# A change to a kernel

A Trainium2 kernel in Tile for eight cores. Each change is traced through the code before it is run; then its result is given, and at the end why.

## The inputs

From the reference program:

~~~python
kernel_name = 'mk_perceiver_d1_seqx_r2_d1a2cd'
~~~

The reference program's inputs, by name, type and shape, before any split over the cores:

~~~text
x: bfloat16 [8, 128, 512]
ctx_1024: bfloat16 [8, 2048, 512]
L0_xattn_Wq: bfloat16 [512, 512]
L0_xattn_Wk: bfloat16 [512, 512]
L0_xattn_Wv: bfloat16 [512, 512]
L0_xattn_Wo: bfloat16 [512, 512]
L0_attn_key: bfloat16 [1024, 2, 512]
L0_attn_value: bfloat16 [1024, 2, 512]
L0_attn_in_w: bfloat16 [1536, 512]
L0_attn_in_b: bfloat16 [1536]
L0_attn_out_w: bfloat16 [512, 512]
L0_attn_out_b: bfloat16 [512]
L0_ffn_router_w: bfloat16 [8, 512]
L0_ffn_w1: bfloat16 [8, 512, 2048]
L0_ffn_w2: bfloat16 [8, 2048, 512]
~~~

## The kernel

This version passes the check below.

~~~python
from concourse import mybir
import concourse.bass as bass
from concourse.masks import make_identity
from concourse.kernels.custom_comms.mesh import (
    tile_mesh_allgather_device,
    tile_mesh_einops_device,
)
G8 = [list(range(8))]
BF = mybir.dt.bfloat16
F32 = mybir.dt.float32
F16 = mybir.dt.float16
I32 = mybir.dt.int32
U32 = mybir.dt.uint32
AF = mybir.ActivationFunctionType
OP = mybir.AluOpType
AX = mybir.AxisListType
CORES = ("core_a", "core_b", "hbm")
RND = 1536.0
EPS = 1e-5
SUM_MAX = 2.0**40
CAP = 321
ISQ = 1.0 / (32.0 ** 0.5)
SLOTS = [(0, 128), (128, 128), (256, 65)]
def input_shard_spec():
    return {
        "x": (CORES, None, None),
        "ctx_1024": (CORES, None, None),
        "L0_ffn_w1": (CORES, None, None),
        "L0_ffn_w2": (CORES, None, None),
    }
PIECES = [(0, 256), (256, 256)]
SUMS = {5: 0, 7: 1, 9: 2, 11: 3, 13: 4, 14: 5}
PLAN = [
    ([], [(2, (0, 1)), (2, (2, 3))], []),
    ([], [(3, (0, 1)), (3, (2, 3))], [0]),
    ([2], [(4, (0, 1))], []),
    ([3], [(6, (0,))], [1, 2]),
    ([4], [(4, (2, 3))], []),
    ([5], [], [3, 4]),
    ([6], [(5, (0, 1))], []),
    ([7], [], [5, 6]),
    ([8], [(5, (2, 3))], []),
    ([9], [(6, (1,))], [7, 8]),
    ([10], [(6, (2, 3))], []),
    ([11], [], [9, 10]),
    ([12], [(7, (0, 1))], []),
    ([], [(7, (2, 3))], [11, 12]),
    ([13, 14], [], []),
    ([15], [], [13, 14]),
]
def layer_norm(nc, sb, x, out, cst, tag, parts=1):
    w = 512 // parts
    st = sb.tile([128, parts, 6], F32, name="ln_st_" + tag)
    mv = sb.tile([128, 2], F32, name="ln_mv_" + tag)
    lv = sb.tile([128, 1], F32, name="ln_lv_" + tag)
    rs = sb.tile([128, 1], F32, name="ln_rs_" + tag)
    for i in range(parts):
        nc.vector.bn_stats(st[:, i, :], x[:, i * w : (i + 1) * w])
    nc.vector.bn_aggr(mv[:], st[:])
    nc.scalar.activation(lv[:], mv[:, 1:2], AF.Ln, bias=cst["eps"][:])
    nc.scalar.activation(rs[:], lv[:], AF.Exp, scale=-0.5)
    nc.vector.tensor_scalar(out=out, in0=x, scalar1=mv[:, 0:1], scalar2=rs[:], op0=OP.subtract, op1=OP.mult)
def all_max(tc, sb, m, cols, tag):
    nc = tc.nc
    n, k = m.shape[1], len(cols)
    ag = sb.tile([128, 8, n], F32, name="gm_ag_" + tag)
    tile_mesh_allgather_device(tc, ag[:], m[:], "R p f -> S p R f", replica_groups=G8)
    mr = sb.tile([128, k], F32, name="gm_mr_" + tag)
    for i, (a, b) in enumerate(cols):
        nc.vector.tensor_reduce(out=mr[:, i : i + 1], in_=ag[:, :, a:b], op=OP.max, axis=AX.XY)
    g = sb.tile([128, k], F32, name="gm_" + tag)
    nc.gpsimd.partition_all_reduce(g[:], mr[:], 128, bass.bass_isa.ReduceOp.max)
    return g, ag
def keep_warm(nc, ps_tile, cst, n):
    for _ in range(n):
        nc.tensor.matmul(ps_tile, lhsT=cst["warm"][:, 0:128], rhs=cst["warm"][:, 0:128], start=True, stop=True, skip_group_check=True)
def constants(nc, cp):
    c = {}
    nc.scalar.preload_act_table_set("natural_log_exp_and_others")
    c["warm"] = cp.tile([128, 512], BF, name="warm")
    nc.vector.memset(c["warm"][:], 0.0)
    c["identf"] = cp.tile([128, 128], F32, name="identf")
    make_identity(nc, c["identf"][:])
    c["eps"] = cp.tile([128, 1], F32, name="eps")
    nc.vector.memset(c["eps"][:], EPS)
    c["rnd"] = cp.tile([128, 1], F32, name="rnd")
    nc.vector.memset(c["rnd"][:], RND)
    c["ones32"] = cp.tile([128, 32], BF, name="ones32")
    nc.vector.memset(c["ones32"][:], 1.0)
    c["ones1"] = cp.tile([1, 128], BF, name="ones1")
    nc.vector.memset(c["ones1"][:], 1.0)
    c["one8"] = cp.tile([128, 8], F32, name="one8")
    nc.vector.memset(c["one8"][:], 1.0)
    c["ident"] = cp.tile([128, 128], BF, name="ident")
    nc.vector.tensor_copy(c["ident"][:], c["identf"][:])
    c["ones128"] = cp.tile([128, 128], F32, name="ones128")
    nc.gpsimd.memset(c["ones128"][:], 1.0)
    c["mask_i"] = cp.tile([128, 128], I32, name="mask_i")
    nc.gpsimd.iota(c["mask_i"][:], pattern=[[-1, 128]], base=128, channel_multiplier=1)
    c["keyrow"] = cp.tile([128, 128], F32, name="keyrow")
    nc.gpsimd.iota(c["keyrow"][:], pattern=[[4, 4], [16, 8], [1, 4]], base=0, channel_multiplier=0, allow_small_or_imprecise_dtypes=True)
    c["slot"] = cp.tile([128, CAP], BF, name="slotiota")
    nc.gpsimd.iota(c["slot"][:], pattern=[[1, CAP]], base=-160, channel_multiplier=0, allow_small_or_imprecise_dtypes=True)
    c["two"] = cp.tile([128, 8], F32, name="two")
    nc.vector.memset(c["two"][:], 3e38)
    c["iota8"] = cp.tile([128, 8], F32, name="iota8")
    nc.gpsimd.iota(c["iota8"][:], pattern=[[1, 8]], base=0, channel_multiplier=0, allow_small_or_imprecise_dtypes=True)
    return c
def late_constants(nc, cp, c):
    mi = c["mask_i"]
    nc.vector.tensor_single_scalar(out=mi[:], in_=mi[:], scalar=3, op=OP.bitwise_and)
    mf = cp.tile([128, 128], F32, name="mask_f")
    nc.vector.tensor_copy(mf[:], mi[:])
    c["mk"] = cp.tile([128, 128], BF, name="mk")
    c["mq"] = cp.tile([128, 128], BF, name="mq")
    nc.vector.memset(c["mk"][:], 0.0)
    nc.vector.memset(c["mq"][:], 0.0)
    nc.vector.tensor_scalar(out=c["mk"][0:4, :], in0=mf[0:4, :], scalar1=0.0, scalar2=None, op0=OP.is_equal)
    nc.vector.tensor_scalar(out=c["mq"][0:4, :], in0=mf[0:4, :], scalar1=0.0, scalar2=1e30, op0=OP.is_equal, op1=OP.mult)
    nc.vector.memset(c["mk"][32:33, :], 1.0)
    nc.vector.memset(c["mq"][32:33, :], -1e30)
    kr = c["keyrow"]
    kd = cp.tile([128, 128], F32, name="keydiag")
    nc.vector.tensor_mul(kd[:], kr[:], c["identf"][:])
    kc = cp.tile([128, 1], F32, name="keycol")
    nc.vector.reduce_sum(kc[:], kd[:], axis=AX.X)
    c["before"] = cp.tile([128, 128], BF, name="before")
    nc.vector.tensor_scalar(out=c["before"][:], in0=kr[:], scalar1=kc[:], scalar2=None, op0=OP.is_gt)
def load_my_weights(nc, ins, t, sb, pid):
    t["wn"] = sb.tile([128, 2, 512], BF, name="wn")
    in_w, out_w = ins["L0_attn_in_w"], ins["L0_attn_out_w"]
    nc.sync.dma_start(out=t["wn"][:, 0, :], in_=in_w[bass.ds(pid * 128, 128), :])
    nc.sync.dma_start(out=t["wn"][0:64, 1, :], in_=in_w[bass.ds(pid * 64 + 1024, 64), :])
    nc.sync.dma_start(out=t["wn"][64:128, 1, :], in_=out_w[bass.ds(pid * 64, 64), :])
def load_inputs(tc, ins, kp, sb, pid):
    nc = tc.nc
    t = {}
    def plain(name, shape, src, pool, eng=nc.sync):
        t[name] = pool.tile(shape, BF, name=name)
        eng.dma_start(out=t[name][:], in_=src)
    def trans(name, src, rows, parts, pool):
        t[name] = pool.tile([128, 4, rows], BF, name=name)
        n = rows // parts
        for i in range(parts):
            nc.sync.dma_start_transpose(out=t[name][:, :, i * n : (i + 1) * n], in_=src[i * n : (i + 1) * n, :])
    ctx = ins["ctx_1024"][0]
    plain("x", [128, 512], ins["x"][0], kp, nc.scalar)
    trans("WkT0", ins["L0_xattn_Wk"][0:256, :], 256, 1, sb)
    trans("ctxT0", ctx[0:256, :], 256, 1, sb)
    trans("WkT1", ins["L0_xattn_Wk"][256:512, :], 256, 1, sb)
    trans("ctxT1", ctx[256:512, :], 256, 1, sb)
    trans("WvT", ins["L0_xattn_Wv"][:, :], 512, 1, sb)
    trans("WqT", ins["L0_xattn_Wq"][:, :], 512, 1, sb)
    for c in range(2, 8):
        trans("ctxT%d" % c, ctx[256 * c : 256 * c + 256, :], 256, 1, sb)
        if c == 3:
            load_my_weights(nc, ins, t, sb, pid)
    trans("WoT", ins["L0_xattn_Wo"][:, :], 512, 1, sb)
    plain("rw", [8, 512], ins["L0_ffn_router_w"][:, :], kp)
    plain("ib", [1, 1536], ins["L0_attn_in_b"][:].unsqueeze(0), kp)
    plain("ob", [1, 512], ins["L0_attn_out_b"][:].unsqueeze(0), kp)
    t["w1"] = kp.tile([128, 4, 2048], BF, name="w1")
    t["w2"] = kp.tile([128, 16, 512], BF, name="w2")
    t["w1_src"] = ins["L0_ffn_w1"][0].rearrange("(k p) f -> p k f", p=128)
    t["w2_src"] = ins["L0_ffn_w2"][0].rearrange("(k p) f -> p k f", p=128)
    return t
def cross_attention(tc, t, kp, sb, ps, cst, x1, ext, safe):
    nc = tc.nc
    W = Weights(tc, t, kp, sb, ps, cst)
    KT = [sb.tile([128, 4, 256], BF, name="KT%d" % c) for c in range(8)]
    V = [sb.tile([128, 512], BF, name="V%d" % i) for i in range(16)]
    QT = sb.tile([128, 4, 128], BF, name="QT")
    O = ps.tile([128, 4, 128], F32, name="O")
    PT, A = {}, {}
    mark = sb.tile([128, 1], F32, name="mark")
    rwT = kp.tile([128, 4, 8], BF, name="rwT")
    xn = sb.tile([128, 512], BF, name="xn")
    layer_norm(nc, sb, t["x"][:], xn[:], cst, "a")
    def k_group(c, gs):
        p = ps.tile([128, 512], F32, name="pk", tag="pj", bufs=2)
        for i, g in enumerate(gs):
            for e in range(4):
                nc.tensor.matmul(p[:, i * 256 : (i + 1) * 256], lhsT=t["WkT%d" % (g // 2)][:, e, g % 2 * 128 : g % 2 * 128 + 128], rhs=t["ctxT%d" % c][:, e, :], start=(e == 0), stop=(e == 3))
        nc.vector.tensor_copy(KT[c][:, gs[0] : gs[-1] + 1, :], p[:, 0 : 256 * len(gs)].rearrange("p (g k) -> p g k", g=len(gs)))
    def v_group(i):
        p = ps.tile([128, 512], F32, name="pv", tag="pj", bufs=2)
        o = (i % 2) * 128
        for e in range(4):
            nc.tensor.matmul(p[:], lhsT=t["ctxT%d" % (i // 2)][:, e, o : o + 128], rhs=t["WvT"][:, e, :], start=(e == 0), stop=(e == 3))
        nc.vector.tensor_copy(V[i][:], p[:])
    def scores(i):
        S = ps.tile([128, 4, 512], F32, name="S", tag="S")
        o = (i % 2) * 128
        for g in range(4):
            for j in range(4):
                r = slice(32 * j, 32 * j + 32)
                nc.tensor.matmul(S[:, j, g * 128 : (g + 1) * 128], lhsT=KT[i // 2][r, g, o : o + 128], rhs=QT[r, g, :], start=True, stop=True)
        P = sb.tile([128, 4, 512], BF, name="P", bufs=6)
        nc.scalar.activation(P[:], S[:], AF.Exp, scale=ISQ)
        PT[i] = P
        if i % 2 and i < 12:
            A[i // 2] = sb.tile([128, 4, 512], BF, name="A", tag="A", bufs=3)
            nc.gpsimd.tensor_tensor(out=A[i // 2][:], in0=PT[i - 1][:], in1=P[:], op=OP.add)
    def router():
        prw = ps.tile([128, 4, 8], BF, name="prw", tag="pj", bufs=2)
        for e in range(4):
            nc.tensor.transpose(prw[:, e, :], t["rw"][:, e * 128 : (e + 1) * 128], cst["ident"][0:8, 0:8])
        nc.vector.tensor_copy(rwT[:], prw[:])
    def row_sum(src, first, last):
        for j in range(4):
            nc.tensor.matmul(den[32 * j : 32 * j + 32, :], lhsT=cst["ones32"][:], rhs=src[:, j, :], start=first, stop=last, skip_group_check=True)
    def av(i):
        P = PT[i]
        for g in range(4):
            for j in range(4):
                h = g * 4 + j
                nc.tensor.matmul(O[32 * j : 32 * j + 32, g, :], lhsT=V[i][:, 32 * h : 32 * h + 32], rhs=P[:, j, g * 128 : (g + 1) * 128],
                                 start=(i == 0 and g == 0), stop=(i == 15), skip_group_check=True)
        if 12 <= i < 15:
            row_sum(P, False, False)
        if i in SUMS:
            row_sum(A[SUMS[i]], i == 5, False)
    wp = ps.tile([128, 512], F32, name="wp", tag="pj", bufs=2)
    for i in range(10):
        nc.tensor.matmul(wp[:], lhsT=cst["warm"][:, 0:128], rhs=cst["warm"][:], start=True, stop=True)
    k_group(0, (0, 1))
    k_group(0, (2, 3))
    pt = ps.tile([128, 4, 128], BF, name="pt_a", tag="pj", bufs=2)
    for e in range(4):
        nc.tensor.transpose(pt[:, e, :], xn[:, e * 128 : (e + 1) * 128], cst["ident"][:])
    xnT = sb.tile([128, 4, 128], BF, name="xnT")
    nc.vector.tensor_copy(xnT[:], pt[:])
    k_group(1, (0, 1))
    k_group(1, (2, 3))
    v_group(0)
    pq = ps.tile([128, 4, 128], F32, name="pq", tag="pj", bufs=2)
    for g in range(4):
        for e in range(4):
            nc.tensor.matmul(pq[:, g, :], lhsT=t["WqT"][:, e, g * 128 : (g + 1) * 128], rhs=xnT[:, e, :], start=(e == 0), stop=(e == 3))
    nc.vector.tensor_copy(QT[:], pq[:])
    v_group(1)
    OT = sb.tile([128, 4, 128], BF, name="OT")
    if safe:
        exact_attention(nc, t, sb, ps, cst, KT, V, QT, O, k_group, v_group, W, router)
        nc.vector.tensor_copy(OT[:], O[:])
        nc.vector.memset(ext[:], 1.0)
    else:
        den = ps.tile([128, 512], F32, name="den")
        for i in range(16):
            if i == 3:
                W.max_send()
            scores(i)
            if i == 7:
                W.max_spread()
            if i == 9:
                W.quantise()
            vs, ks, avs = PLAN[i]
            if i >= 13:
                for c, gs in ks:
                    k_group(c, gs)
            if i == 15:
                for n in vs:
                    v_group(n)
            for n in avs:
                av(n)
            if i < 15:
                for n in vs:
                    v_group(n)
            if i < 13:
                for c, gs in ks:
                    k_group(c, gs)
            if i == 8:
                W.max_receive()
            if i == 10:
                router()
            if i == 11:
                W.finish()
                nc.gpsimd.partition_all_reduce(mark[:], cst["eps"][:], 128, bass.bass_isa.ReduceOp.max)
        row_sum(PT[15], False, True)
        av(15)
        wp = ps.tile([128, 4, 512], F32, name="wp2", tag="S")
        keep_warm(nc, wp[:, 0, 0:128], cst, 30)
        lden = sb.tile([128, 512], F32, name="lden")
        rden = sb.tile([128, 512], F32, name="rden")
        nc.scalar.activation(lden[:], den[:], AF.Ln)
        nc.scalar.activation(rden[:], lden[:], AF.Exp, scale=-1.0)
        nc.vector.tensor_copy(mark[:], lden[:, 0:1])
        nc.vector.tensor_reduce(out=ext[:, 0:1], in_=den[:], op=OP.max, axis=AX.X)
        for k in range(2):
            gs = slice(2 * k, 2 * k + 2)
            nc.vector.tensor_tensor(out=OT[:, gs, :], in0=O[:, gs, :], in1=rden[:, 256 * k : 256 * k + 256].rearrange("p (g q) -> p g q", g=2), op=OP.mult)
        nc.vector.tensor_reduce(out=ext[:, 1:2], in_=den[:], op=OP.min, axis=AX.X)
    po = [ps.tile([128, 256], F32, name="po%d" % k, tag="pj", bufs=2) for k in range(2)]
    for gs in ((0, 1), (2, 3)):
        for k in range(2):
            for g in gs:
                nc.tensor.matmul(po[k][:], lhsT=OT[:, g, :], rhs=t["WoT"][:, g, 256 * k : 256 * k + 256], start=(g == 0), stop=(g == 3))
    if not safe:
        keep_warm(nc, wp[:, 0, 0:128], cst, 14)
    for k in range(2):
        h = slice(256 * k, 256 * k + 256)
        nc.vector.tensor_tensor(out=x1[:, h], in0=po[k][:], in1=t["x"][:, h], op=OP.add)
    return rwT, W
def exact_attention(nc, t, sb, ps, cst, KT, V, QT, O, k_group, v_group, W, router):
    for c in range(2, 8):
        k_group(c, (0, 1))
        k_group(c, (2, 3))
    for i in range(2, 16):
        v_group(i)
    router()
    W.max_send()
    W.max_spread()
    W.max_receive()
    W.quantise()
    W.finish()
    for g in range(4):
        for j in range(4):
            h, r = 4 * g + j, slice(32 * j, 32 * j + 32)
            S = ps.tile([128, 4, 512], F32, name="S_rows", tag="S")
            for c in range(8):
                nc.tensor.matmul(S[:, c // 2, c % 2 * 256 : c % 2 * 256 + 256], lhsT=QT[r, g, :], rhs=KT[c][r, g, :], start=(c % 2 == 0), stop=True, skip_group_check=True)
            mx = sb.tile([128, 1], F32, name="row_max", bufs=2)
            nc.vector.tensor_reduce(out=mx[:], in_=S[:], op=OP.max, axis=AX.XY)
            nm = sb.tile([128, 1], F32, name="row_nmax", bufs=2)
            nc.vector.tensor_scalar(out=nm[:], in0=mx[:], scalar1=-ISQ, scalar2=None, op0=OP.mult)
            P = sb.tile([128, 4, 512], BF, name="P", bufs=6)
            dn = sb.tile([128, 1], F32, name="row_den", bufs=2)
            nc.scalar.activation(P[:], S[:], AF.Exp, bias=nm[:], scale=ISQ, accum_out=dn[:])
            rd = sb.tile([128, 1], F32, name="row_rden", bufs=2)
            nc.vector.reciprocal(rd[:], dn[:])
            Pn = sb.tile([128, 4, 512], BF, name="P_rows", tag="A", bufs=3)
            nc.vector.tensor_scalar(out=Pn[:], in0=P[:], scalar1=rd[:], scalar2=None, op0=OP.mult)
            PT = sb.tile([128, 16, 128], BF, name="PT_rows", bufs=2)
            for a in range(4):
                pt = ps.tile([128, 4, 128], BF, name="pt_rows", tag="pj", bufs=2)
                for b in range(4):
                    nc.tensor.transpose(pt[:, b, :], Pn[:, a, b * 128 : (b + 1) * 128], cst["ident"][:])
                nc.vector.tensor_copy(PT[:, 4 * a : 4 * a + 4, :], pt[:])
            for i in range(16):
                nc.tensor.matmul(O[32 * j : 32 * j + 32, g, :], lhsT=V[i][:, 32 * h : 32 * h + 32], rhs=PT[:, i, :], start=(i == 0 and g == 0), stop=(i == 15), skip_group_check=True)
class Weights:
    def __init__(self, tc, t, kp, sb, ps, cst):
        self.tc, self.t, self.kp, self.sb, self.ps, self.cst = tc, t, kp, sb, ps, cst
        nc = tc.nc
        self.ws = kp.tile([128, 2], F32, name="ws")
        self.wi = kp.tile([128, 2], F32, name="wi")
        self.ws8 = kp.tile([128, 1], F32, name="ws8")
        self.wq = kp.tile([128, 8, 4, 256], BF, name="wq")
        self.brow = kp.tile([1, 1536], BF, name="brow")
    def max_send(self):
        nc, sb, t = self.tc.nc, self.sb, self.t
        wm = sb.tile([128, 2], F32, name="wm")
        for a in range(2):
            nc.vector.tensor_reduce(out=wm[:, a : a + 1], in_=t["wn"][:, a, :], op=OP.max, axis=AX.X, apply_absolute_value=True)
        ag = sb.tile([128, 8, 2], F32, name="wm_ag")
        last = ["WkT0", "WkT1", "WqT", "WvT", "WoT"] + ["ctxT%d" % c for c in range(8)]
        for k, name in enumerate(last):
            nc.gpsimd.tensor_copy(ag[:, k // 2, k % 2 : k % 2 + 1], t[name][:, 3, -1:])
        tile_mesh_allgather_device(self.tc, ag[:], wm[:], "R p f -> S p R f", replica_groups=G8)
        self.ag = ag
    def max_spread(self):
        nc, sb, ag, t = self.tc.nc, self.sb, self.ag, self.t
        mr = sb.tile([128, 2], F32, name="wm_mr")
        nc.vector.tensor_reduce(out=mr[:], in_=ag[:].rearrange("p r f -> p f r"), op=OP.max, axis=AX.X)
        dg = sb.tile([128, 2, 128], F32, name="wm_dg")
        for a in range(2):
            nc.scalar.activation(dg[:, a, :], self.cst["identf"][:], AF.Identity, scale=mr[:, a : a + 1])
        self.dg = dg
        for w in ("w1", "w2"):
            nc.scalar.copy(t[w][:, 0, 0:2], mr[:])
            nc.sync.dma_start(out=t[w][:], in_=t[w + "_src"])
    def max_receive(self):
        nc, sb, dg = self.tc.nc, self.sb, self.dg
        pb = self.ps.tile([128, 256], F32, name="wm_pb", tag="pj", bufs=2)
        nc.tensor.matmul(pb[:], lhsT=self.cst["ones128"][:], rhs=dg[:].rearrange("p a q -> p (a q)"), start=True, stop=True)
        mx = sb.tile([128, 2], F32, name="wm_mx")
        nc.vector.tensor_reduce(out=mx[:, 0:1], in_=pb[:, 0:192], op=OP.max, axis=AX.X)
        nc.vector.tensor_reduce(out=mx[:, 1:2], in_=pb[:, 192:256], op=OP.max, axis=AX.X)
        nc.vector.tensor_scalar(out=self.ws[:], in0=mx[:], scalar1=1.0 / 127.0, scalar2=1e-8, op0=OP.mult, op1=OP.max)
        nc.vector.reciprocal(self.wi[:], self.ws[:])
        nc.vector.tensor_scalar(out=self.ws8[:], in0=self.ws[:, 0:1], scalar1=1e8, scalar2=None, op0=OP.mult)
    def quantise(self):
        nc, sb, t = self.tc.nc, self.sb, self.t
        pt = self.ps.tile([128, 4, 2, 128], BF, name="wq_pt", tag="pj", bufs=2)
        for a in range(2):
            for e in range(4):
                nc.tensor.transpose(pt[:, e, a, :], t["wn"][:, a, e * 128 : (e + 1) * 128], self.cst["ident"][:])
        h = sb.tile([128, 4, 256], F16, name="wq_h")
        pv = pt[:].rearrange("p e a i -> p e (a i)")
        for a, b, k in ((0, 192, 0), (192, 256, 1)):
            nc.vector.tensor_scalar(out=h[:, :, a:b], in0=pv[:, :, a:b], scalar1=self.wi[:, k : k + 1], scalar2=RND, op0=OP.mult, op1=OP.add)
        self.mine = sb.tile([128, 1024], BF, name="wq_mine")
        nc.vector.tensor_scalar(out=self.mine[:], in0=h[:].rearrange("p e i -> p (e i)"), scalar1=RND + 127.0, scalar2=RND, op0=OP.min, op1=OP.subtract)
        nc.gpsimd.tensor_scalar(out=self.brow[:], in0=t["ib"][:], scalar1=self.wi[0:1, 0:1], scalar2=None, op0=OP.mult)
    def finish(self):
        tile_mesh_allgather_device(self.tc, self.wq[:].rearrange("p r e i -> p r (e i)"), self.mine[:], "R p f -> S p R f", replica_groups=G8)
    def block(self, w, e, g):
        return self.wq[:, 4 * w + g, e, 0:128]
    def whole(self, w, e):
        return self.wq[:, :, e, 64 * w : 64 * w + 64]
def self_attention(tc, t, W, sb, ps, cst, y1, x2, ext, flag):
    nc = tc.nc
    ws, ws8, brow = W.ws, W.ws8, W.brow
    def tiny(name, dt=F32, n=1):
        return sb.tile([128, n], dt, name=name)
    wt = ps.tile([128, 2, 512], F32, name="wt", tag="SH0")
    k1 = ps.tile([128, 2, 512], F32, name="k1", tag="SH1")
    warm = lambda n: keep_warm(nc, wt[:, 0, 0:128], cst, n)
    m1 = tiny("m1", n=5)
    PX = [ps.tile([128, 512], F32, name="px%d" % w, tag="px%d" % w) for w in range(3)]
    halves = [PX[1][:, 0:256], k1[:, 0, 0:256]]
    block = lambda w, g: PX[0][:, g * 128 : g * 128 + 128] if w == 0 else halves[g // 2][:, g % 2 * 128 : g % 2 * 128 + 128]
    warm(8)
    nc.tensor.matmul(PX[2][:], lhsT=cst["ones1"][:], rhs=brow[:, 1024:1536], start=True, stop=False)
    for w in range(2):
        for g in range(4):
            f0 = w * 512 + g * 128
            nc.tensor.matmul(block(w, g), lhsT=brow[:, f0 : f0 + 128], rhs=cst["ones1"][:], start=(g == 0 or 2 * w == g), stop=False, skip_group_check=True)
    warm(4)
    xn = sb.tile([128, 512], BF, name="xn2")
    layer_norm(nc, sb, y1[:], xn[:], cst, "b")
    pt = ps.tile([128, 4, 128], BF, name="pt_b", tag="tiny")
    for e in range(4):
        nc.tensor.transpose(pt[:, e, :], xn[:, e * 128 : (e + 1) * 128], cst["ident"][:])
    warm(6)
    xnT = sb.tile([128, 4, 128], BF, name="xnT2")
    nc.vector.tensor_copy(xnT[:], pt[:])
    nc.vector.reciprocal(ext[:, 1:2], ext[:, 1:2])
    good = tiny("good")
    nc.vector.tensor_scalar(out=good[:], in0=ext[:, 0:1], scalar1=ext[:, 1:2], scalar2=SUM_MAX, op0=OP.max, op1=OP.is_le)
    nc.vector.tensor_scalar(out=m1[:, 4:5], in0=good[:], scalar1=-1.0, scalar2=1.0, op0=OP.mult, op1=OP.add)
    for e in range(4):
        nc.tensor.matmul(PX[2][:], lhsT=xnT[:, e, :], rhs=W.whole(2, e), start=False, stop=(e == 3))
    nc.vector.tensor_reduce(out=m1[:, 3:4], in_=PX[2][:], op=OP.max, axis=AX.X, apply_absolute_value=True)
    for w in range(2):
        for g in range(4):
            for e in range(4):
                nc.tensor.matmul(block(w, g), lhsT=W.block(w, e, g), rhs=xnT[:, e, :], start=False, stop=(e == 3), skip_group_check=True)
            if w == 1 and g % 2:
                nc.vector.tensor_reduce(out=m1[:, 1 + g // 2 : 2 + g // 2], in_=halves[g // 2], op=OP.max, axis=AX.X, apply_absolute_value=True)
        if w == 0:
            nc.vector.tensor_reduce(out=m1[:, 0:1], in_=PX[0][:], op=OP.max, axis=AX.X, apply_absolute_value=True)
    warm(20)
    gm1, ag1 = all_max(tc, sb, m1, [(0, 4), (0, 1)], "1")
    g1, g1q = gm1[:, 0:1], gm1[:, 1:2]
    warm(36)
    rg = tiny("rg")
    nc.vector.reciprocal(rg[:], g1)
    r = tiny("r")
    nc.vector.tensor_scalar(out=r[:], in0=rg[:], scalar1=127.0, scalar2=ws8[:], op0=OP.mult, op1=OP.min)
    X16 = [sb.tile([128, 512], F16, name="X16_%d" % w) for w in range(3)]
    XI = [sb.tile([128, 512], BF, name="XI%d" % w) for w in range(3)]
    for src, w, h in ((PX[0][:], 0, slice(0, 512)), (halves[0], 1, slice(0, 256)), (halves[1], 1, slice(256, 512)), (PX[2][:], 2, slice(0, 512))):
        nc.scalar.activation(X16[w][:, h], src, AF.Identity, bias=cst["rnd"][:], scale=r[:])
    mq = tiny("mq", F16)
    nc.vector.tensor_scalar(out=mq[:], in0=g1q, scalar1=r[:], scalar2=RND, op0=OP.mult, op1=OP.add)
    sxa = tiny("sxa")
    nc.vector.tensor_scalar(out=sxa[:], in0=g1, scalar1=ws[:, 0:1], scalar2=1.0 / 127.0, op0=OP.mult, op1=OP.mult)
    mqi = tiny("mqi")
    nc.vector.tensor_scalar(out=mqi[:], in0=mq[:], scalar1=-RND, scalar2=None, op0=OP.add)
    sx = tiny("sx")
    nc.vector.tensor_scalar(out=sx[:], in0=sxa[:], scalar1=1e-8, scalar2=None, op0=OP.max)
    rq = tiny("rq")
    nc.vector.reciprocal(rq[:], mqi[:])
    sxq = tiny("sxq")
    nc.vector.tensor_scalar(out=sxq[:], in0=sx[:], scalar1=ISQ * 1e8, scalar2=None, op0=OP.mult)
    rat = tiny("rat")
    nc.vector.tensor_scalar(out=rat[:], in0=rq[:], scalar1=127.0, scalar2=sxq[:], op0=OP.mult, op1=OP.min)
    def whole_number(w):
        nc.vector.tensor_scalar(out=XI[w][:], in0=X16[w][:], scalar1=RND + 127.0, scalar2=RND, op0=OP.min, op1=OP.subtract)
    whole_number(0)
    q16 = sb.tile([128, 512], F16, name="q16")
    nc.vector.tensor_scalar(out=q16[:], in0=XI[0][:], scalar1=rat[:], scalar2=RND, op0=OP.mult, op1=OP.add)
    sqa = tiny("sqa")
    nc.vector.tensor_scalar(out=sqa[:], in0=mqi[:], scalar1=sx[:], scalar2=ISQ / 127.0, op0=OP.mult, op1=OP.mult)
    QI = sb.tile([128, 512], BF, name="QI")
    nc.vector.tensor_scalar(out=QI[:], in0=q16[:], scalar1=RND + 127.0, scalar2=RND, op0=OP.min, op1=OP.subtract)
    whole_number(1)
    sq = tiny("sq")
    nc.vector.tensor_scalar(out=sq[:], in0=sqa[:], scalar1=1e-8, scalar2=None, op0=OP.max)
    sx8 = tiny("sx8")
    nc.vector.tensor_scalar(out=sx8[:], in0=sx[:], scalar1=1e8, scalar2=None, op0=OP.mult)
    ssc = tiny("ssc")
    nc.vector.tensor_scalar(out=ssc[:], in0=sq[:], scalar1=sx[:], scalar2=None, op0=OP.mult)
    whole_number(2)
    if flag is not None:
        fl, bad = tiny("fl"), tiny("bad")
        nc.vector.tensor_reduce(out=fl[:], in_=ag1[:, :, 4:5], op=OP.max, axis=AX.XY)
        nc.gpsimd.partition_all_reduce(bad[:], fl[:], 128, bass.bass_isa.ReduceOp.max)
    S = [ps.tile([128, 2, 512], F32, name="S2_%d" % k, tag="SH%d" % k) for k in range(2)]
    for j in range(4):
        nc.tensor.matmul(S[j // 2][:, j % 2, 0:128], lhsT=cst["mk"][:], rhs=cst["mq"][:], start=True, stop=False, skip_group_check=True)
    for g in range(4):
        for j in range(4):
            rr = slice(32 * j, 32 * j + 32)
            for c in range(4):
                q = slice(g * 128 + 32 * c, g * 128 + 32 * c + 32)
                nc.tensor.matmul(S[j // 2][32 * c : 32 * c + 32, j % 2, 32 * g : 32 * g + 32], lhsT=QI[rr, q], rhs=XI[1][rr, q], start=False, stop=True,
                                 tile_position=(32 * j, 32 * c), skip_group_check=True)
    SM = sb.tile([128, 16, 32], F32, name="SM")
    mxr = tiny("mxr", n=16)
    E = sb.tile([128, 16, 32], BF, name="E")
    sm = tiny("sm", n=16)
    rsm = tiny("rsm", n=16)
    Pn = sb.tile([128, 16, 32], BF, name="Pn")
    PTq = sb.tile([128, 512], BF, name="PTq")
    for hf in range(2):
        hs = slice(8 * hf, 8 * hf + 8)
        Sv = S[hf][:, :, 0:128].rearrange("p j (g k) -> p j g k", g=4)
        nc.vector.tensor_reduce(out=mxr[:, hs].rearrange("p (j g) -> p j g", j=2), in_=Sv, op=OP.max, axis=AX.X)
        nc.vector.tensor_tensor(out=SM[:, hs, :].rearrange("p (j g) k -> p j g k", j=2), in0=Sv,
                                in1=mxr[:, hs].rearrange("p (j g) -> p j g", j=2).unsqueeze(3).to_broadcast([128, 2, 4, 32]), op=OP.subtract)
        nc.scalar.activation(E[:, hs, :], SM[:, hs, :], AF.Exp, scale=ssc[:])
    keep_warm(nc, PX[0][:, 0:128], cst, 50)
    hh = [slice(0, 8), slice(8, 16)]
    for hf, eng in enumerate((nc.vector, nc.vector)):
        nc.vector.reduce_sum(sm[:, hh[hf]], E[:, hh[hf], :], axis=AX.X)
        nc.vector.reciprocal(rsm[:, hh[hf]], sm[:, hh[hf]])
        eng.scalar_tensor_tensor(out=Pn[:, hh[hf], :], in0=E[:, hh[hf], :], scalar=1.0, in1=rsm[:, hh[hf]].unsqueeze(2).to_broadcast([128, 8, 32]), op0=OP.mult, op1=OP.mult)
    for hf in range(2):
        nc.vector.transpose(PTq[:, 256 * hf : 256 * hf + 256], Pn[:, hh[hf], :].rearrange("p h k -> p (h k)"))
    H = [ps.tile([128, 2, 512], F32, name="H2_%d" % k, tag="SH%d" % k) for k in range(2)]
    m2 = tiny("m2", n=2)
    for k in range(2):
        for j in range(4):
            for g in range(4):
                for c in (2 * k, 2 * k + 1):
                    rr = slice(32 * c, 32 * c + 32)
                    h = g * 4 + j
                    o = (j * 4 + g) * 32
                    nc.tensor.matmul(H[k][32 * j : 32 * j + 32, c % 2, 32 * g : 32 * g + 32], lhsT=XI[2][rr, 32 * h : 32 * h + 32], rhs=PTq[rr, o : o + 32], start=True, stop=True,
                                     tile_position=(32 * c, 32 * j), skip_group_check=True)
        nc.vector.tensor_reduce(out=m2[:, k : k + 1], in_=H[k][:, :, 0:128], op=OP.max, axis=AX.XY, apply_absolute_value=True)
    keep_warm(nc, PX[0][:, 0:128], cst, 18)
    g2, _ = all_max(tc, sb, m2, [(0, 2)], "2")
    keep_warm(nc, PX[0][:, 0:128], cst, 24)
    rg2 = tiny("rg2")
    nc.vector.reciprocal(rg2[:], g2[:])
    rh = tiny("rh")
    nc.vector.tensor_scalar(out=rh[:], in0=rg2[:], scalar1=127.0, scalar2=sx8[:], op0=OP.mult, op1=OP.min)
    sh = tiny("sh")
    nc.vector.tensor_scalar(out=sh[:], in0=g2[:], scalar1=sx[:], scalar2=1.0 / 127.0, op0=OP.mult, op1=OP.mult)
    h16 = [sb.tile([128, 2, 4, 32], F16, name="h16_%d" % k) for k in range(2)]
    Hq = [H[k][:, :, 0:128].rearrange("p c (g q) -> p c g q", g=4) for k in range(2)]
    nc.scalar.activation(h16[1][:], Hq[1], AF.Identity, bias=cst["rnd"][:], scale=rh[:])
    nc.vector.tensor_scalar(out=h16[0][:], in0=Hq[0], scalar1=rh[:], scalar2=RND, op0=OP.mult, op1=OP.add)
    so = tiny("so")
    nc.vector.tensor_scalar(out=so[:], in0=sh[:], scalar1=1e-8, scalar2=ws[:, 1:2], op0=OP.max, op1=OP.mult)
    HI = sb.tile([128, 4, 128], BF, name="HI")
    HIv = HI[:].rearrange("p g (c q) -> p g c q", c=4)
    def whole_heads(k):
        nc.vector.tensor_scalar(out=HIv[:, :, 2 * k : 2 * k + 2], in0=h16[k][:].rearrange("p c g q -> p g c q"), scalar1=RND + 127.0, scalar2=RND, op0=OP.min, op1=OP.subtract)
    whole_heads(0)
    rso = tiny("rso")
    nc.vector.reciprocal(rso[:], so[:])
    whole_heads(1)
    orow = sb.tile([1, 512], BF, name="orow")
    nc.scalar.activation(orow[:], t["ob"][:], AF.Identity, scale=rso[0:1, :])
    so8 = tiny("so8")
    nc.vector.tensor_scalar(out=so8[:], in0=so[:], scalar1=1e8, scalar2=None, op0=OP.mult)
    if flag is not None:
        nc.vector.tensor_copy(flag[:], bad[0:1, :])
    py = [ps.tile([128, 256], F32, name="py%d" % i, tag=("px0", "px2")[i]) for i in range(2)]
    m3 = tiny("m3", n=2)
    for i in range(2):
        cs = slice(4 * i, 4 * i + 4)
        for g in range(4):
            nc.tensor.matmul(py[i][:], lhsT=HI[:, g, :], rhs=W.whole(3, g)[:, cs, :], start=(g == 0), stop=False)
    for i in range(2):
        nc.tensor.matmul(py[i][:], lhsT=cst["ones1"][:], rhs=orow[:, 256 * i : 256 * i + 256], start=False, stop=True)
        nc.vector.tensor_reduce(out=m3[:, i : i + 1], in_=py[i][:], op=OP.max, axis=AX.X, apply_absolute_value=True)
    keep_warm(nc, PX[1][:, 0:128], cst, 18)
    g3, _ = all_max(tc, sb, m3, [(0, 2)], "3")
    keep_warm(nc, PX[1][:, 0:128], cst, 60)
    rg3 = tiny("rg3")
    nc.vector.reciprocal(rg3[:], g3[:])
    ry = tiny("ry")
    nc.vector.tensor_scalar(out=ry[:], in0=rg3[:], scalar1=127.0, scalar2=so8[:], op0=OP.mult, op1=OP.min)
    sya = tiny("sya")
    nc.vector.tensor_scalar(out=sya[:], in0=g3[:], scalar1=so[:], scalar2=1.0 / 127.0, op0=OP.mult, op1=OP.mult)
    y16 = sb.tile([128, 512], F16, name="y16")
    YI = sb.tile([128, 512], BF, name="YI")
    a, b = slice(0, 256), slice(256, 512)
    nc.scalar.activation(y16[:, b], py[1][:], AF.Identity, bias=cst["rnd"][:], scale=ry[:])
    nc.vector.tensor_scalar(out=y16[:, a], in0=py[0][:], scalar1=ry[:], scalar2=RND, op0=OP.mult, op1=OP.add)
    sy = tiny("sy")
    nc.vector.tensor_scalar(out=sy[:], in0=sya[:], scalar1=1e-8, scalar2=None, op0=OP.max)
    for h in (a, b):
        nc.vector.tensor_scalar(out=YI[:, h], in0=y16[:, h], scalar1=RND + 127.0, scalar2=RND, op0=OP.min, op1=OP.subtract)
    for h, eng in ((a, nc.vector), (b, nc.vector)):
        eng.scalar_tensor_tensor(out=x2[:, h], in0=YI[:, h], scalar=sy[:], in1=y1[:, h], op0=OP.mult, op1=OP.add)
def route(tc, sb, ps, cst, xc, rs, rwT):
    nc = tc.nc
    pl = ps.tile([128, 8], F32, name="pl", tag="tiny", bufs=1)
    xcT = [sb.tile([128, 2, 128], BF, name="xcT%d" % k) for k in range(2)]
    for k in range(2):
        pt = ps.tile([128, 2, 128], BF, name="pt_c", tag="m", bufs=4)
        for e in range(2):
            nc.tensor.transpose(pt[:, e, :], xc[k][:, e * 128 : (e + 1) * 128], cst["ident"][:])
        nc.vector.tensor_copy(xcT[k][:], pt[:])
    for e in range(4):
        nc.tensor.matmul(pl[:], lhsT=xcT[e // 2][:, e % 2, :], rhs=rwT[:, e, :], start=(e == 0), stop=(e == 3))
    top = sb.tile([128, 8], F32, name="top")
    nc.vector.max(top[:], pl[:])
    two = cst["two"]
    nc.vector.tensor_copy(two[:, 0:2], top[:, 0:2])
    rest = sb.tile([128, 8], F32, name="rest")
    nc.vector.match_replace(out=rest[:], in_to_replace=two[:], in_values=pl[:], imm_value=-3e38)
    M = sb.tile([128, 8, 1], BF, name="M")
    nc.vector.tensor_tensor(out=M[:, :, 0], in0=rest[:], in1=pl[:], op=OP.not_equal)
    nl1 = sb.tile([128, 1], F32, name="nl1")
    nc.vector.tensor_scalar(out=nl1[:], in0=top[:, 0:1], scalar1=rs[:], scalar2=-1.0, op0=OP.mult, op1=OP.mult)
    e2 = sb.tile([128, 1], F32, name="e2")
    nc.scalar.activation(e2[:], top[:, 1:2], AF.Exp, bias=nl1[:], scale=rs[:])
    sw = sb.tile([128, 1], F32, name="sw")
    nc.scalar.activation(sw[:], e2[:], AF.Silu)
    tix = sb.tile([128, 8], U32, name="tix")
    nc.vector.max_index(tix[:], top[:], pl[:])
    return M, (tix, e2)
def gates(nc, sb, cst, tix, e2):
    tif = sb.tile([128, 2], F32, name="tif")
    nc.vector.tensor_copy(tif[:], tix[:, 0:2])
    o0 = sb.tile([128, 8], F32, name="o0")
    nc.vector.tensor_scalar(out=o0[:], in0=cst["iota8"][:], scalar1=tif[:, 0:1], scalar2=None, op0=OP.is_equal)
    o1 = sb.tile([128, 8], F32, name="o1")
    nc.vector.tensor_scalar(out=o1[:], in0=cst["iota8"][:], scalar1=tif[:, 1:2], scalar2=None, op0=OP.is_equal)
    dn = sb.tile([128, 1], F32, name="dn")
    nc.vector.tensor_scalar(out=dn[:], in0=e2[:], scalar1=1.0, scalar2=None, op0=OP.add)
    g0 = sb.tile([128, 1], F32, name="g0")
    nc.vector.reciprocal(g0[:], dn[:])
    o2 = sb.tile([128, 8], F32, name="o2")
    nc.vector.scalar_tensor_tensor(out=o2[:], in0=o1[:], scalar=e2[:], in1=o0[:], op0=OP.mult, op1=OP.add)
    G = sb.tile([128, 8], F32, name="G")
    nc.vector.tensor_scalar(out=G[:], in0=o2[:], scalar1=g0[:], scalar2=None, op0=OP.mult)
    return G
def experts(tc, t, sb, ps, cst, rwT, x2, outs):
    nc = tc.nc
    st = sb.tile([128, 2, 6], F32, name="ln_st_c")
    mv = sb.tile([128, 2], F32, name="ln_mv_c")
    for i in range(2):
        nc.vector.bn_stats(st[:, i, :], x2[:, 256 * i : 256 * i + 256])
    nc.vector.bn_aggr(mv[:], st[:])
    xc = [sb.tile([128, 256], BF, name="xc%d" % k) for k in range(2)]
    for k in range(2):
        nc.vector.tensor_scalar(out=xc[k][:], in0=x2[:, 256 * k : 256 * k + 256], scalar1=mv[:, 0:1], scalar2=None, op0=OP.subtract)
    lv = sb.tile([128, 1], F32, name="ln_lv_c")
    rs = sb.tile([128, 1], F32, name="ln_rs_c")
    nc.scalar.activation(lv[:], mv[:, 1:2], AF.Ln, bias=cst["eps"][:])
    nc.scalar.activation(rs[:], lv[:], AF.Exp, scale=-0.5)
    nm = sb.tile([128, 1], F32, name="ln_nm_c")
    nc.vector.tensor_scalar(out=nm[:], in0=mv[:, 0:1], scalar1=rs[:], scalar2=-1.0, op0=OP.mult, op1=OP.mult)
    xf = sb.tile([128, 512], BF, name="xf")
    XP = [(0, 128), (128, 128), (256, 256)]
    for a, w in XP[:1] + [(128, 384)]:
        nc.scalar.activation(xf[:, a : a + w], x2[:, a : a + w], AF.Identity, bias=nm[:], scale=rs[:])
    XA = [sb.tile([128, 8, w], BF, name="XA%d" % h) for h, (a, w) in enumerate(XP)]
    def send_tokens(h, stream):
        a, w = XP[h]
        tile_mesh_allgather_device(tc, XA[h][:], xf[:, a : a + w], "R p f -> S p R f", replica_groups=G8, stream=stream)
    send_tokens(0, "b")
    M, chosen = route(tc, sb, ps, cst, xc, rs, rwT)
    wt = ps.tile([128, 128], F32, name="wt3", tag="dt", bufs=2)
    keep_warm(nc, wt[:], cst, 24)
    MR = sb.tile([128, 8, 1], BF, name="MR")
    tile_mesh_einops_device(tc, MR[:], M[:], rearrange="R p S f -> S p R f", replica_groups=G8)
    send_tokens(1, "c")
    send_tokens(2, "b")
    pr = ps.tile([128, 1], F32, name="pr", tag="tiny", bufs=1)
    for r in range(8):
        nc.tensor.matmul(pr[:], lhsT=cst["before"][:], rhs=MR[:, r, :], start=(r == 0), stop=(r == 7))
    keep_warm(nc, wt[:], cst, 12)
    incl = sb.tile([128, 8], F32, name="incl")
    nc.vector.tensor_tensor_scan(incl[:], cst["one8"][:], MR[:, :, 0], 0.0, op0=OP.mult, op1=OP.add)
    off = sb.tile([128, 8], F32, name="off")
    nc.vector.tensor_scalar(out=off[:], in0=MR[:, :, 0], scalar1=-4097.0, scalar2=4096.0 - 160.0, op0=OP.mult, op1=OP.add)
    sl = sb.tile([128, 8], F32, name="sl")
    nc.vector.scalar_tensor_tensor(out=sl[:], in0=off[:], scalar=pr[:], in1=incl[:], op0=OP.add, op1=OP.add)
    D = [sb.tile([128, CAP], BF, name="D%d" % r) for r in range(8)]
    for r in range(8):
        nc.vector.tensor_scalar(out=D[r][:], in0=cst["slot"][:], scalar1=sl[:, r : r + 1], scalar2=None, op0=OP.is_equal)
    SO = sb.tile([128, 8], F32, name="SO")
    tile_mesh_einops_device(tc, SO[:].unsqueeze(2), sl[:].unsqueeze(2), rearrange="R p S f -> S p R f", replica_groups=G8)
    res = sb.tile([128, 512], F32, name="res")
    nc.vector.tensor_tensor(out=res[:], in0=x2[:], in1=xf[:], op=OP.add)
    resq = sb.tile([128, 512], F32, name="resq")
    for c in range(4):
        for l in range(8):
            (nc.sync, nc.scalar)[l % 2].dma_start(out=resq[l * 16 + c * 4 : l * 16 + c * 4 + 4, :], in_=res[c * 32 + l * 4 : c * 32 + l * 4 + 4, :])
    G = gates(nc, sb, cst, *chosen)
    bufT = [sb.tile([128, CAP], BF, name="bufT%d" % e) for e in range(4)]
    pd = [ps.tile([128, CAP], F32, name="pd%d" % e, tag="m", bufs=4) for e in range(4)]
    for r in range(8):
        for e in range(2):
            nc.tensor.matmul(pd[e][:], lhsT=XA[e][:, r, :], rhs=D[r][:], start=(r == 0), stop=(r == 7))
    for e in range(2):
        for r in range(8):
            nc.tensor.matmul(pd[2 + e][:], lhsT=XA[2][:, r, e * 128 : e * 128 + 128], rhs=D[r][:], start=(r == 0), stop=(r == 7))
    for e in range(4):
        (nc.vector.tensor_copy if e % 2 else nc.scalar.copy)(bufT[e][:], pd[e][:])
    hT = [sb.tile([128, CAP], BF, name="hT%d" % f) for f in range(16)]
    Dg = [sb.tile([128, CAP], BF, name="Dg%d" % r) for r in range(8)]
    for r in range(8):
        nc.vector.tensor_scalar(out=Dg[r][:], in0=cst["slot"][:], scalar1=SO[:, r : r + 1], scalar2=G[:, r : r + 1], op0=OP.is_equal, op1=OP.mult)
    DT = sb.tile([128, 3, 1024], BF, name="DT")
    ph = {}
    def hidden(f, es):
        if 0 in es:
            ph[f] = ps.tile([128, CAP], F32, name="ph", tag="m", bufs=4)
        for e in es:
            nc.tensor.matmul(ph[f][:], lhsT=t["w1"][:, e, f * 128 : (f + 1) * 128], rhs=bufT[e][:], start=(e == 0), stop=(e == 3))
        if 3 in es:
            nc.scalar.activation(hT[f][:], ph.pop(f)[:], AF.Silu)
    hidden(0, range(3))
    hidden(1, range(3))
    hidden(0, [3])
    hidden(1, [3])
    for f in range(2, 16):
        hidden(f, range(4))
        if f in (9, 11, 13):
            s = (f - 9) // 2
            o, n = SLOTS[s]
            pdt = ps.tile([128, 1024], BF, name="pdt", tag="dt", bufs=2)
            for r in range(8):
                nc.tensor.transpose(pdt[0:n, r * 128 : (r + 1) * 128], Dg[r][:, o : o + n], cst["ident"][:])
            for r in range(8):
                cols = slice(r * 128, r * 128 + 128)
                nc.vector.tensor_copy(DT[0:n, s, cols].rearrange("p (l c b) -> p c l b", l=8, c=4), pdt[0:n, cols].rearrange("p (c l b) -> p c l b", c=4, l=8))
    ov = outs[0].rearrange("l (c b r) d -> (l c b) r d", c=4, b=4)
    og, oh, oa, ob = ([None, None] for _ in range(4))
    def second(i, s):
        a, w = PIECES[i]
        o, n = SLOTS[s]
        p2 = ps.tile([128, w], F32, name="p2", tag="m", bufs=4)
        for f in range(16):
            nc.tensor.matmul(p2[0:n, :], lhsT=hT[f][:, o : o + n], rhs=t["w2"][:, f, a : a + w], start=(f == 0), stop=(f == 15))
        nc.vector.tensor_copy(og[i][:, s, :] if s < 2 else oh[i][:], p2[0:n, :])
    def send_most(i):
        tile_mesh_allgather_device(tc, oa[i][:].rearrange("p r s f -> p r (s f)"), og[i][:].rearrange("p s f -> p (s f)"), "R p f -> S p R f", replica_groups=G8)
    def send_rest(i):
        tile_mesh_allgather_device(tc, ob[i][:], oh[i][:], "R p f -> S p R f", replica_groups=G8, stream="b")
    def combine(k):
        i, a = k // 2, k % 2 * 128
        pc = ps.tile([128, 128], F32, name="pc", tag="dt", bufs=2)
        for s, (o, n) in enumerate(SLOTS):
            for r in range(8):
                rhs = oa[i][:, r, s, a : a + 128] if s < 2 else ob[i][:, r, a : a + 128]
                nc.tensor.matmul(pc[:], lhsT=DT[0:n, s, r * 128 : (r + 1) * 128], rhs=rhs, start=(s == 0 and r == 0), stop=(s == 2 and r == 7))
        nc.vector.tensor_tensor(out=fin[k][:], in0=pc[:], in1=resq[:, k * 128 : k * 128 + 128], op=OP.add)
    def send_final(k):
        tile_mesh_allgather_device(tc, FA[k][:], fin[k][:], "R p f -> S p R f", replica_groups=G8, stream="c")
        (nc.sync, nc.scalar)[k % 2].dma_start(out=ov[:, :, k * 128 : k * 128 + 128], in_=FA[k][:])
    fin = [sb.tile([128, 128], BF, name="fin%d" % k) for k in range(4)]
    FA = [sb.tile([128, 8, 128], BF, name="FA%d" % k) for k in range(4)]
    for i, (a, w) in enumerate(PIECES):
        og[i] = sb.tile([128, 2, w], BF, name="og%d" % i)
        oh[i] = sb.tile([65, w], BF, name="oh%d" % i)
        oa[i] = sb.tile([128, 8, 2, w], BF, name="oa%d" % i)
        ob[i] = sb.tile([65, 8, w], BF, name="ob%d" % i)
    second(0, 0)
    second(0, 1)
    send_most(0)
    second(0, 2)
    send_rest(0)
    second(1, 0)
    second(1, 1)
    send_most(1)
    combine(0)
    send_final(0)
    second(1, 2)
    send_rest(1)
    for k in range(1, 4):
        combine(k)
        send_final(k)
def run(tc, ins, outs, flag):
    nc = tc.nc
    pid = nc.sync.partition_id()
    ET = mybir.EngineType
    by_hand = lambda: tc.manual_schedule(engines={ET.PE, ET.DVE, ET.Activation, ET.Pool})
    with tc.sbuf_pool(name="const", bufs=1) as cp, tc.sbuf_pool(name="keep", bufs=1) as kp:
        x1 = kp.tile([128, 512], BF, name="x1")
        ext = kp.tile([128, 2], F32, name="ext")
        with tc.sbuf_pool(name="s1", bufs=1) as sb:
            t = load_inputs(tc, ins, kp, sb, pid)
            with tc.psum_pool(name="ps1", bufs=1, reuse_waits="tile") as ps, by_hand():
                cst = constants(nc, cp)
                late_constants(nc, cp, cst)
                rwT, W = cross_attention(tc, t, kp, sb, ps, cst, x1, ext, flag is None)
        with tc.sbuf_pool(name="s2", bufs=1, reuse_waits="tile") as sb:
            y1 = sb.tile([128, 512], BF, name="y1")
            tile_mesh_einops_device(tc, y1[:], x1[:], rearrange="R (c b S) f -> S (c R b) f", sizes={"c": 4, "b": 4}, replica_groups=G8)
            x2 = sb.tile([128, 512], F32, name="x2")
            with tc.psum_pool(name="ps2", bufs=1, reuse_waits="tile") as ps:
                with by_hand():
                    self_attention(tc, t, W, sb, ps, cst, y1, x2, ext, flag)
            with tc.psum_pool(name="ps3", bufs=1, reuse_waits="tile") as ps:
                with tc.manual_schedule(engines={ET.PE, ET.Pool, ET.DVE}):
                    experts(tc, t, sb, ps, cst, rwT, x2, outs)
def kernel(tc, ins, outs):
    nc = tc.nc
    with tc.sbuf_pool(name="guard", bufs=1) as gp:
        flag = gp.tile([1, 1], I32, name="flag")
        run(tc, ins, outs, flag)
        redo = nc.values_load(flag[0:1, 0:1], min_val=0, max_val=128)
    with tc.If(redo > 0):
        run(tc, ins, outs, None)
~~~

## The check

Each version is built for the chip and then run in the instruction-level simulator with its race detector on. The run must end, and the outputs must be finite and agree with the reference within bounds. A version can fail by a data race, a semaphore race, a deadlock, NaN or inf, wrong values, a read of memory that it has not written, or a refusal by the build. The simulator fills memory that was never written with NaN and refuses most reads of bytes that still belong to an earlier tile. Tile gives a tile its slot at its first write; tiles of one tag take their slots in the order in which the code first writes them, while other ready work may be reordered; a deadlock over slots is found when the kernel is built.

## Change 1, to the kernel above

~~~diff
--- before.py
+++ after.py
@@ -683,9 +683,9 @@
     res = sb.tile([128, 512], F32, name="res")
     nc.vector.tensor_tensor(out=res[:], in0=x2[:], in1=xf[:], op=OP.add)
     resq = sb.tile([128, 512], F32, name="resq")
+    rv = resq[:].rearrange("(l c b) f -> c l b f", l=8, c=4)
     for c in range(4):
-        for l in range(8):
-            (nc.sync, nc.scalar)[l % 2].dma_start(out=resq[l * 16 + c * 4 : l * 16 + c * 4 + 4, :], in_=res[c * 32 + l * 4 : c * 32 + l * 4 + 4, :])
+        nc.sync.dma_start(out=rv[c], in_=res[c * 32 : c * 32 + 32, :].rearrange("(l b) f -> l b f", l=8))
     G = gates(nc, sb, cst, *chosen)
     bufT = [sb.tile([128, CAP], BF, name="bufT%d" % e) for e in range(4)]
     pd = [ps.tile([128, CAP], F32, name="pd%d" % e, tag="m", bufs=4) for e in range(4)]
@@ -747,10 +747,14 @@
                 nc.tensor.matmul(pc[:], lhsT=DT[0:n, s, r * 128 : (r + 1) * 128], rhs=rhs, start=(s == 0 and r == 0), stop=(s == 2 and r == 7))
         nc.vector.tensor_tensor(out=fin[k][:], in0=pc[:], in1=resq[:, k * 128 : k * 128 + 128], op=OP.add)
     def send_final(k):
-        tile_mesh_allgather_device(tc, FA[k][:], fin[k][:], "R p f -> S p R f", replica_groups=G8, stream="c")
-        (nc.sync, nc.scalar)[k % 2].dma_start(out=ov[:, :, k * 128 : k * 128 + 128], in_=FA[k][:])
+        i, a = k // 2, k % 2 * 128
+        tile_mesh_allgather_device(tc, FA[i][:, :, a : a + 128], fin[k][:], "R p f -> S p R f", replica_groups=G8, stream="c")
+        if k % 2:
+            for h, eng in enumerate((nc.sync, nc.scalar)):
+                rows = slice(64 * h, 64 * h + 64)
+                eng.dma_start(out=ov[rows, :, i * 256 : i * 256 + 256], in_=FA[i][rows])
     fin = [sb.tile([128, 128], BF, name="fin%d" % k) for k in range(4)]
-    FA = [sb.tile([128, 8, 128], BF, name="FA%d" % k) for k in range(4)]
+    FA = [sb.tile([128, 8, 256], BF, name="FA%d" % i) for i in range(2)]
     for i, (a, w) in enumerate(PIECES):
         og[i] = sb.tile([128, 2, w], BF, name="og%d" % i)
         oh[i] = sb.tile([65, w], BF, name="oh%d" % i)
~~~

### Trace

1. The diff, hunk by hunk.
   - Hunk 1 adds the view `rv` of `resq` and replaces 32 copies of four rows, alternating between `nc.sync` and `nc.scalar`, with four `nc.sync` copies. Their operands have shape [8, 4, 512]. Buffers: `res`, `resq`, both [128, 512] F32 in SBUF. No PSUM.
   - Hunk 2a changes `send_final`: each gather targets `FA[i][:, :, a : a + 128]`, and output copies are issued only at odd `k`, in two halves of 64 partitions.
   - Hunk 2b replaces four `FA` tiles of [128, 8, 128] BF with two of [128, 8, 256].

2. Row mapping of hunk 1 as index arithmetic. The old line writes `resq[l * 16 + c * 4 : l * 16 + c * 4 + 4, :]` from `res[c * 32 + l * 4 : ...+ 4, :]`. In the new view, `"(l c b) f -> c l b f"` with l=8, c=4 gives b=4, and `rv[c][l, b]` names row 16l + 4c + b. The source view names row 32c + 4l + b. For c=0, l=0 rows 0..3 go to 0..3 in both versions. For c=2, l=3 rows 76..79 go to 56..59 in both. For c=3, l=7 rows 124..127 go to 124..127. As a logical permutation the view is right.

3. Is the operand legal as an SBUF access pattern? With R = 512 elements per row, `rv[c]` is [step, count] = [16R, 8], [R, 4], [1, 512], starting at row 4c. Dim 0 moves 16 partitions. Dim 1 moves one whole partition and is not the leading dim. Steps 16R and R with counts 8 and 4 do not merge, since 4R is not 16R. The source is [4R, 8], [R, 4], [1, 512]. Its first two dims cover 32 rows at step R, but the code writes them split, and the printed lines show no merging.

4. What the machine does with that dim. The Trainium skill's DMA page ("DMA: Bandwidth & Descriptors") states that an SBUF-side DMA pattern whose later dim steps whole partitions builds and runs but mis-addresses. The partition comes from dim 0 only, and later steps run on inside that partition's row. Its exemption is a destination walked through a DGE shape register. The views here have Python constants for every bound, and nothing printed asks for such a register.

5. First trip by hand, c=0. Dim 0 visits destination partitions 0, 16, 32, ..., 112. For b=0 the bytes land in `resq` columns 0..511 of those partitions. For b=1 the step of R elements is 2048 bytes along the same partition, past the end of the `resq` row. b=2 and b=3 go to 4096 and 6144 bytes past its start. Partitions 1, 2, 3, 17, 18, 19 and so on receive nothing.

6. Middle and last trips. c=2 starts at partition 8 and visits 8, 24, ..., 120. c=3 visits 12, 28, ..., 124. Over all c the partitions written inside `resq` are the multiples of four: 8 × 4 = 32 of 128. The other 96 rows are never written under this reading. On the source side, c=0 reads partitions 0, 4, ..., 28. If the split survives, b=1..3 reads bytes beyond the 2048-byte row of `res`, belonging to whatever follows. The destination's first two dims remain unmergeable.

7. Who reads the missing rows? `combine` has `in1=resq[:, k * 128 : k * 128 + 128]` with all 128 partitions. At k=0 columns 0..127 of partition 1 are read. No other line in `experts` writes `resq`; the only writers are these four copies. The removed loop had written each block of four rows through dim 0, with no later partition step. So the read meets unwritten bytes, after the copies themselves have already left their tensors. The stray writes can also damage neighbouring tiles of pool `s2`; the placement of those tiles is not printed.

8. Ordering of hunk 1. `res` is produced by a VectorE `tensor_tensor` before the copies, and `combine` reads much later. Tile derives those waits from the accesses. Putting all four copies on one queue removes no explicit wait. Dim 0 has size 8 on both sides as written, so the data uses at most 8 engines, which affects speed; the completion count still reaches 16. The orders close; the addressing does not.

9. Hunk 2a, the gather target. k=0: i=0, a=0. k=1: i=0, a=128. k=2: i=1, a=0. k=3: i=1, a=128. Each target is [128, 8, 128], the source `fin[k]` is [128, 128], and the two column halves of one `FA[i]` are disjoint. The pattern [partition, 8 at step 256, 128 at step 1] keeps the partition in dim 0 alone, so the fault of step 4 does not recur. The helper's body is not printed; its own requirements on a strided target cannot be read. All four stay on stream "c", in the same order as before.

10. Hunk 2a, the stores. At k=1 and k=3, both halves of `FA[i]` have been named as gather targets before the stores are traced, so each store depends on both. `FA[i][rows]` is [64, 8, 256], and `ov[rows, :, i * 256 : i * 256 + 256]` is [64, 8, 256] because `ov` is [128, 8, 512]. Rows 0..63 and 64..127 with columns 0..255 and 256..511 cover the output once. The multi-dim pattern on the `ov` side is in DRAM, where whole-partition steps do not arise. No store is lost at even k, since the odd one carries 256 columns.

11. Hunk 2b, space. Before: 4 × 8 × 128 × 2 = 8192 bytes per partition. After: 2 × 8 × 256 × 2 = 8192 bytes. The total does not change, and the `FA` names are indexed only by i = 0, 1, within the two tiles.

12. Weighing. The output merge closes. The deciding place is `out=rv[c]`, whose second dim steps one partition. On the skill's rule it fails on every schedule: rows b=1..3 go past the end of `resq`, 96 partitions stay unwritten, and `combine(0)` reads them. What is met first is an access outside a tensor or a read of unwritten memory, ahead of NaN in the output. A simulator indexing the pattern flat would accept the correct permutation of step 2, and a builder might refuse it outright; these are the remaining doubts. The forecast is a fault of memory access.

Verdict before the run: it reads memory that it has not written, or goes out of bounds (chance of passing: 35 in 100).

### Result

The version read memory that it had not written, or went out of bounds.

~~~text
concourse.bass_interp.WorkerFailure: Worker process crashed during simulation: 1 (exit code 1), 2 (exit code 1), 3 (exit code 1), 4 (exit code 1), 5 (exit code 1), 6 (exit code 1), 8 (exit code 1)
Worker 1 raised ValueError: res_2084: access pattern [[2048, 8], [1, 2048]] at element offset 0, with 4-byte elements, spans bytes [0, 8192) of each partition, counted from the tensor's first byte there, but the tensor's bytes there are [0, 2048). On trn2 a run past the end does not wrap into the next partition: it lands on whatever is allocated after the tensor in the same one. Keep the access inside the tensor, or allocate one tensor that covers the whole range
(The other workers' errors are in this exception's `raised`, and on stderr.)
~~~

## Trying a fix

Step 6 found it: `res_2084` at offset 0 is the c=0 source, with b and f merged into `[1, 2048]`, 8192 bytes against 2048. Step 5 gives the destination's same slip. Both sides need partitions in dim 0 alone; fixing c and b supplies that in 16 copies.

~~~diff
--- before.py
+++ after.py
@@ -684,7 +684,9 @@
     nc.vector.tensor_tensor(out=res[:], in0=x2[:], in1=xf[:], op=OP.add)
     resq = sb.tile([128, 512], F32, name="resq")
-    rv = resq[:].rearrange("(l c b) f -> c l b f", l=8, c=4)
+    rv = resq[:].rearrange("(l c b) f -> c b l f", l=8, c=4)
+    sv = res[:].rearrange("(c l b) f -> c b l f", c=4, l=8)
     for c in range(4):
-        nc.sync.dma_start(out=rv[c], in_=res[c * 32 : c * 32 + 32, :].rearrange("(l b) f -> l b f", l=8))
+        for b in range(4):
+            nc.sync.dma_start(out=rv[c, b], in_=sv[c, b])
     G = gates(nc, sb, cst, *chosen)
     bufT = [sb.tile([128, CAP], BF, name="bufT%d" % e) for e in range(4)]
~~~

Each copy now has shape [8, 512]: the destination steps 16 partitions and the source 4, both in dim 0, with a last dim of 512 elements inside the 2048-byte row. Sixteen copies of eight rows cover all 128 rows with the old mapping. The tile space is unchanged. Remaining risks are the double integer index on a rearranged view, the tracking of interleaved rows, and the strided `FA` gathers, which the first fault may have hidden. A pass is more likely than not. Chance of passing: 80 in 100.

The patched version passed the check.

The run confirms that sixteen copies, each with partitions in dim 0 alone, build, run and give values within bounds; the patched version was not run on a chip. The patch cures the fault on both sides. It gives up part of the merging: sixteen copies in place of four, though still half of the original 32, all on `nc.sync`. The `FA` hunks stayed in and passed with it, but no run tested them alone.

## Why change 1 failed

The deciding rule is on the Trainium skill's DMA page: an SBUF-side pattern takes its partition from dim 0 alone, and a later step of a whole row stays in the same partition, past the end of the tensor's row. Before the change each copy took four consecutive rows through dim 0, so no later dim stepped a partition.

A chip would be harmed: the skill page says such a DMA builds and runs, and reads or writes whatever is allocated next in the partition (this kernel on a chip: not run).

The trace in hindsight. The decisive rule is in step 4, and step 6 gives the reported access: "b=1..3 reads bytes beyond the 2048-byte row of `res`".

Step 12 is false in "The deciding place is `out=rv[c]`" as far as the reported stop goes: the message names the source. The destination has the same fault in the code, but the printed error does not name it.

The result settles step 12's doubts: neither flat indexing nor a build refusal came first. Step 7's unwritten rows were not reached in the printed error.

To carry over. For every SBUF side of a DMA, source or destination, rearranged view or not, check that only dim 0 steps partitions; a later step of one or more whole rows runs past the end of the row in the same partition. The page exempts only a destination walked through a DGE shape register.
